# A change to a kernel

A Trainium2 kernel in raw Bass for eight cores. Each change is traced through the code before it is run; then its result is given, and at the end why.

## The inputs

From the reference program:

~~~python
kernel_name = 'mk_seq_postln_d1_jaxref_1024_9dcb24'
def setup_inputs(seed: int = 0):
    np.random.seed(seed)
    _w = jnp.asarray
    def _L0_attn_setup():
        import jax, jax.numpy as jnp
        import numpy as np
        B, S, D = (4, 2048, 1024)
        key = jax.random.key(seed)
        k1, k2 = jax.random.split(key)
        x = jax.random.normal(k1, (B, S, D), dtype=jnp.float32)
        W = jax.random.normal(k2, (2 * D, D), dtype=jnp.float32) * 0.02
        return {'x': x, 'W': W}
    _L0_attn_in = _L0_attn_setup()
    def _L0_ffn_setup():
        import jax, jax.numpy as jnp
        import numpy as np
        DIM = 1024
        def _reference_tuple_inner(x, W_r, W_k, W_v, mu_r, mu_k):
            B, T, C = x.shape
            x_prev = jnp.concatenate([jnp.zeros((B, 1, C), x.dtype), x[:, :-1, :]], axis=1)
            xr = mu_r * x + (1.0 - mu_r) * x_prev
            xk = mu_k * x + (1.0 - mu_k) * x_prev
            r = jax.nn.sigmoid(jnp.einsum('btc,dc->btd', xr, W_r))
            k = jnp.einsum('btc,dc->btd', xk, W_k)
            k_act = jnp.square(jax.nn.relu(k))
            out = r * jnp.einsum('btc,dc->btd', k_act, W_v)
            new_state = x[:, -1, :]
            return (out, new_state)
        key = jax.random.key(seed)
        ks = jax.random.split(key, 6)
        B, T, C = (8, 2048, DIM)
        x = jax.random.normal(ks[0], (B, T, C), dtype=jnp.float32)
        s = 1.0 / np.sqrt(C)
        W_r = jax.random.uniform(ks[1], (C, C), jnp.float32, -s, s)
        W_k = jax.random.uniform(ks[2], (C, C), jnp.float32, -s, s)
        W_v = jax.random.uniform(ks[3], (C, C), jnp.float32, -s, s)
        mu_r = jax.random.uniform(ks[4], (C,), jnp.float32)
        mu_k = jax.random.uniform(ks[5], (C,), jnp.float32)
        return {'x': x, 'W_r': W_r, 'W_k': W_k, 'W_v': W_v, 'mu_r': mu_r, 'mu_k': mu_k}
    _L0_ffn_in = _L0_ffn_setup()
    _d = {
        "L0_attn_x": _L0_attn_in["x"],
        "L0_attn_W": _L0_attn_in["W"],
        "L0_ffn_W_r": _L0_ffn_in["W_r"],
        "L0_ffn_W_k": _L0_ffn_in["W_k"],
        "L0_ffn_W_v": _L0_ffn_in["W_v"],
        "L0_ffn_mu_r": _L0_ffn_in["mu_r"],
        "L0_ffn_mu_k": _L0_ffn_in["mu_k"],
    }
    _x0 = _d["L0_attn_x"]
    _d["L0_attn_x"] = jax.random.normal(jax.random.fold_in(jax.random.key(seed), 1), (8, 2048, 1024), dtype=_x0.dtype)
    del _x0
    return _d
~~~

## The kernel

This version passes the check below. Parts that the changes do not touch are left out, as marked.

~~~python
import contextlib
import itertools
import numpy as np
import concourse.bass as bass
import concourse.mybir as mybir
# ... lines 6 to 11 stand in the diff
S, D = 2048, 1024
NCH = D // 128
NQ = S // 128
EPS = 1e-5
BASE = 16_416
KB = 1024
NST = 5
NROW = 6
STG_B = 513 * 4 + 12
ORDER = [15, 3, 14, 2, 13, 1, 0, 12, 11, 10, 9, 8, 7, 6, 5, 4]
LAST = ORDER[-1]
POS = {q: p for p, q in enumerate(ORDER)}
def build_program():
    nc = bass.Bass("TRN2", target_bir_lowering=False)
    def din(name, shape):
        return nc.dram_tensor(name, shape, F32, kind="ExternalInput").ap()
# ... lines 28 to 35 left out
    x1t_d = nc.dram_tensor("x1t", [D, S + 128], F32, kind="Internal").ap()
    wc_d = nc.dram_tensor("wc", [3, 2, 7, 512, 512], BF16, kind="Internal").ap()
    ka_d = nc.dram_tensor("ka", [D, S], F32, kind="Internal").ap()
    r_d = nc.dram_tensor("r", [S, D], F32, kind="Internal").ap()
    def at(name, shape, dt, off):
        return nc.alloc_sbuf_tensor_at(name, shape, dt, offset=BASE + off, align_bytes=4).ap()
    def hilo(name, n, w, off):
        hi = at(name + "H", [128, n * w], BF16, off).rearrange("p (c w) -> p c w", w=w)
        lo = at(name + "L", [128, n * w], BF16, off + 2 * n * w).rearrange("p (c w) -> p c w", w=w)
        return hi, lo
    oA, oB, oC, oD, oE, oF, oG = 0, 32 * KB, 64 * KB, 96 * KB, 128 * KB, 160 * KB, 176 * KB
    oST = 192 * KB
    oX = oST + NST * STG_B
    oM = oX + 4 * KB
    K = [hilo("K0", 8, 512, oA), hilo("K1", 8, 512, oB), hilo("K2", 8, 512, oC), hilo("K3", 8, 512, oE)]
    V = [hilo("V0", 4, 1024, oA + 16 * KB), hilo("V1", 4, 1024, oB + 16 * KB),
         hilo("V2", 4, 1024, oC + 16 * KB), hilo("V3", 4, 1024, oF)]
    WK, WV = hilo("WK", 8, 1024, oD), hilo("WV", 8, 1024, oE)
    XP = [hilo("XP0", 8, 512, oF), hilo("XP1", 8, 512, oG), hilo("XP2", 8, 512, oF), hilo("XP3", 8, 512, oG)]
    XQ = [hilo("XQ0", 8, 512, oE + 16 * KB), hilo("XQ1", 8, 512, oE),
          hilo("XQ2", 8, 512, oE + 16 * KB), XP[3]]
    STG = [at(f"STG{i}", [128, 513], F32, oST + i * STG_B) for i in range(NST)]
    PROB = at("PROB", [128, 2048], F32, oD)
    PROBS = at("PROBS", [128, 512], F32, oD + 28 * KB)
# ... lines 60 to 70 stand in the diff
    def slots(name, offs):
        return [at(f"{name}{m}", [128, 4096], BF16, o).rearrange("p (h c w) -> p h c w", h=2, w=512)
                for m, o in enumerate(offs)]
    WA = slots("WA", [oE + 16 * KB, oE + 24 * KB, oG + 8 * KB, oF + 8 * KB, oF, oC, oG])
    WB = slots("WB", [oA, oA + 8 * KB, oD + 16 * KB, oA + 24 * KB, oA + 16 * KB, oB + 24 * KB, oD + 8 * KB])
    W = [WA, WB, WA]
    AC = [[(seven(f"AC{b}{p}H", 256, o), seven(f"AC{b}{p}L", 256, o + 3584)) for p, o in enumerate(offs)]
          for b, offs in enumerate([[oD + 24 * KB, oC + 8 * KB, oC + 15 * KB, oC + 22 * KB],
                                    [oE, oE + 7 * KB, oB + 8 * KB, oB + 15 * KB]])]
    TP = [at(f"TP{i}", [128, 1024], F32, o) for i, o in enumerate([oD + 4 * KB, oB, oB + 4 * KB])]
    SU = [at(f"SU{i}", [128, 1024], F32, o) for i, o in enumerate([oX, oD])]
    SN = [at(f"SN{i}", [128, 512], F32, o) for i, o in enumerate([oE + 14 * KB, oC + 29 * KB, oD + 4 * KB])]
    OUT = [at(f"OUT{i}", [128, 512], F32, o) for i, o in enumerate([oD + 6 * KB, oB + 22 * KB, oST + 4 * STG_B])]
    RR = [at(f"RR{i}", [128, 1024], F32, oA + o * KB) for i, o in enumerate([0, 4, 24, 28, 8, 12])]
    X1 = [at(f"X1_{i}", [128, 1024], F32, o)
          for i, o in enumerate([oA + 16 * KB, oA + 20 * KB, oB + 24 * KB, oB + 28 * KB, oD + 8 * KB, oD + 12 * KB])]
    IDN = at("IDN", [128, 128], F32, oM)
    MASK = at("MASK", [128, 128], F32, oM + 512)
    MUR = at("MUR", [128, NCH], F32, oM + 1024)
    MUK = at("MUK", [128, NCH], F32, oM + 1056)
    NEGM = [at(f"NEGM{i}", [128, 1], F32, oM + 1088 + 4 * i) for i in range(3)]
    MX4 = at("MX4", [128, 4], F32, oM + 1104)
    Z4 = [at(f"Z4_{i}", [128, 4], F32, oM + (1120, 1336, 1352)[i]) for i in range(3)]
    ZC = at("ZC", [128, 1], F32, oM + 1136)
    RZ = [at(f"RZ{i}", [128, 1], F32, oM + 1140 + 4 * i) for i in range(2)]
    BN = at("BN", [128, 12], F32, oM + 1152)
    MV = [at(f"MV{i}", [128, 2], F32, oM + 1200 + 8 * i) for i in range(2)]
    VE = [at(f"VE{i}", [128, 1], F32, oM + 1216 + 4 * i) for i in range(2)]
    RS = [at(f"RS{i}", [128, 1], F32, oM + 1224 + 4 * i) for i in range(2)]
    NEGH = at("NEGH", [128, 1], F32, oM + 1232)
    CONST0 = nc.alloc_sbuf_tensor_at("CONST0", [128, 1], F32, offset=BASE + oM + 1236, align_bytes=4)
    nc.const_aps.register(F32, 0.0, CONST0.ap())
    NM = [at(f"NM{i}", [128, 1], F32, oM + 1240 + 4 * i) for i in range(2)]
    NB = [at(f"NB{i}", [128, 1], F32, oM + 1248 + 4 * i) for i in range(2)]
    SM = [at(f"SM{i}", [128, 1], F32, oM + 1256 + 4 * i) for i in range(2)]
    SQ = [at(f"SQ{i}", [128, 1], F32, oM + 1264 + 4 * i) for i in range(2)]
    MUR1 = at("MUR1", [128, NCH], F32, oM + 1272)
    MUK1 = at("MUK1", [128, NCH], F32, oM + 1304)
    ZERO = at("ZERO", [128, 512], F32, oX)
    PS = [nc.alloc_psum_tensor(f"ps{i}", [128, 512], F32).ap() for i in range(8)]
    stack = contextlib.ExitStack()
    def sem(name):
        return stack.enter_context(nc.semaphore(name))
    ld_c = sem("ld_c")
    ld_st = [sem(f"ld_st{i}") for i in range(NST)]
    ld_z, st_x1, st_xt = ([sem(f"{n}{i}") for i in range(2)] for n in ("ld_z", "st_x1", "st_xt"))
    st_zero = sem("st_zero")
    st_w = {o: sem(f"st_w{o // KB}") for o in sorted(set(UNIT_AT))}
    ld_w = [sem(f"ld_w{i}") for i in range(3)]
# ... lines 120 to 125 stand in the diff
    pe_m = {m: sem(f"pe_m{m}") for m in range(1, 8)}
    v_step, v_st, v_p, v_pt = sem("v_step"), sem("v_st"), sem("v_p"), sem("v_pt")
    v_negm, v_z, v_var, v_x1 = sem("v_negm"), sem("v_z"), sem("v_var"), sem("v_x1")
    v_ut, v_w, v_mx, v_ac = sem("v_ut"), sem("v_w"), sem("v_mx"), sem("v_ac")
    v_c = {k: sem(f"v_c{k}") for k in (11, 22, 21, 12)}
    v_u = {k: sem(f"v_u{k}") for k in (2, 3, 4)}
    v_last = sem("v_last")
    v_rm, v_y, v_init = sem("v_rm"), sem("v_y"), sem("v_init")
    a_st, a_p, a_pt, a_exp, a_xt = sem("a_st"), sem("a_p"), sem("a_pt"), sem("a_exp"), sem("a_xt")
    a_w, a_mx, a_ac, a_u1, a_y = sem("a_w"), sem("a_mx"), sem("a_ac"), sem("a_u1"), sem("a_y")
# ... lines 136 to 142 stand in the diff
        c = slice(h * 512, (h + 1) * 512)
        return "st", d[cc * 128:(cc + 1) * 128, c], w[0][:, cc, c], w[1][:, cc, c]
    CH = []
    N = {}
    def add(name, items):
        N[name] = (len(CH), len(CH) + len(items))
        CH.extend(items)
    def unit(u):
        d, p = (fk_d, fr_d, fv_d)[u // 4], u % 4
        add(f"u{u}", [("w", d[c * 128:(c + 1) * 128, h * 512:(h + 1) * 512], u) for c in (p, p + 4) for h in range(2)])
    def mixed(x):
        tt, p = 3 - x % 16 // 4, x % 4
        add(f"m{x}", [("m", x1t_d[c * 128:(c + 1) * 128, tt * 512 + 127:tt * 512 + 640], 2 * x + e)
                      for e, c in enumerate((p + 4, p))])
# ... lines 157 to 180 stand in the diff
        last[i] = n
    def landed(wait, n):
        wait(ld_st[PLACE[n]], 16 * NTH[n])
    n_plain = list(itertools.accumulate(1 if c[0] == "st" else 0 for c in CH))
    def plain(n):
# ... lines 186 to 192 stand in the diff
        return ("V" if (j >= 2) != (tt == 3) else "K"), j % 2, tt
    def G(q):
        return q // 4 + 1
    def first(q):
        return sum(G(p) for p in ORDER[:POS[q]])
    def wid(q, g):
        return min(512, (q + 1) * 128 - g * 512)
    def before(q):
        return ORDER[POS[q] - 1] if POS[q] > 0 else None
    def after(q):
        return ORDER[POS[q] + 1] if POS[q] < 15 else None
    FIRST = [(15, 0), (15, 1), (15, 2), (15, 3), (3, 0)]
    SCORES = {15: [(14, 0), (14, 1)], 3: [(14, 2), (14, 3), (2, 0)], 14: [(13, 0), (13, 1)],
              2: [(13, 2), (13, 3), (1, 0), (0, 0)], 13: [(12, 0), (12, 1)], 1: [(12, 2), (12, 3)],
              0: [(11, 0)], 12: [(11, 1), (11, 2)], LAST: []}
    for q in range(11, LAST, -1):
        SCORES[q] = [(q - 1, g) for g in range(G(q - 1))]
    def ended(blocks):
        return [c for c, g in blocks if g == G(c) - 1]
    def place(q, g):
        w = wid(q, g)
        return PS[g][:, 0:w] if q > 3 else PS[5][:, 0:w] if q == 0 else PS[4][:, 0:w]
# ... lines 215 to 217 left out
    def there(q, g):
        if q == 0:
            return 2
        p = before(q)
        while p is not None and (G(p) <= g or (p > 3) != (q > 3)):
            p = before(p)
        return p
    def stored(wait, units):
        for u in units:
            wait(st_w[UNIT_AT[u]], 32 * UNIT_AT[:u + 1].count(UNIT_AT[u]))
    PTI, NPT, OLDPT, PHI, OLDPH, lastt, lasth = [], [], [], [], [], {}, {}
    for k in range(40):
        i = k % 3 if k < first(11) else k % 2
        j = k % 2 if k < first(7) else 2
        PTI.append(i)
        OLDPT.append(lastt.get(i))
        NPT.append(1 if OLDPT[k] is None else NPT[OLDPT[k]] + 1)
        PHI.append(j)
        OLDPH.append(lasth.get(j))
        lastt[i], lasth[j] = k, k
    def turned(wait, k):
        wait(ld_pt[PTI[k]], 16 * NPT[k])
    def at_once(q):
# ... lines 241 to 248 stand in the diff
        return (3 - n % 8 // 2) * 512
    PROD = {1: (2, 0), 2: (0, 1), 3: (6, 2), 4: (1, 6), 5: (3, 3), 6: (4, 4), 7: (5, 5)}
    ORDER_P = (1, 2, 6, 7, 5, 4, 3)
    QUARTERS = [(i, j, u) for u in range(2) for i, j in ((0, 0), (1, 1), (1, 0), (0, 1))]
    BANKS = (0, 1, 2, 3, 6, 7)
    BANKS8 = (4, 5, 2, 3, 6, 7, 0, 1)
    def bank(n, k):
        t = 7 * n + ORDER_P.index(k)
        return PS[BANKS[t % 6] if t < 14 else BANKS8[(t - 14) % 8]]
# ... lines 258 to 260 left out
    def product_read(wait, n, k):
        if k == 1:
            wait(a_u1, n + 1)
        elif k in (6, 7, 5):
# ... lines 265 to 273 left out
    def pair_free(wait, x):
        if x >= 6:
            wait(v_ac, 2 * (x - 1))
        elif x >= 4:
            wait(pe_s, 40)
        elif x > 0:
            wait(v_ac, 2 * x)
        else:
            wait(v_pt, first(8) + 3)
    def sync_program(sy):
        def store_unit(u):
            sy.wait_ge(v_w, u + 1)
            o, p = unit_out(u), u % 4
            for h in range(2):
                dst = wc_d[u // 4, h, :, p * 128:(p + 1) * 128, :].rearrange("m p w -> p m w")
                sy.dma_start(out=dst, in_=o[h]).then_inc(st_w[UNIT_AT[u]], 16)
        def load(n):
            if OLD[n] is not None:
# ... lines 292 to 296 left out
                else:
                    sy.wait_ge(v_w, old[2] + 1)
            dst = STG[PLACE[n]] if CH[n][0] == "m" else STG[PLACE[n]][:, 0:512]
            sy.dma_start(out=dst, in_=CH[n][1]).then_inc(ld_st[PLACE[n]], 16)
            if OLD[n] is not None and CH[OLD[n]][0] == "w" and OLD[n] + 1 == N[f"u{CH[OLD[n]][2]}"][1]:
                store_unit(CH[OLD[n]][2])
        def load_half(s, m, h, done):
            src = wc_d[s, h, m, :, :].rearrange("(c p) w -> p c w", p=128)
            sy.dma_start(out=W[s][m][:, h], in_=src).then_inc(done, 16)
        def load_slot(s, m, done):
            for h in range(2):
                load_half(s, m, h, done)
# ... lines 309 to 319 left out
        def store_out(o):
            b, (i, j, u) = o // 8, QUARTERS[o % 8]
            t0 = tokens(2 * b) + i * 256
            if b < 4:
                sy.wait_ge(a_ka, o + 1)
                r0 = j * 512 + u * 256
                dst = ka_d[r0:r0 + 256, t0:t0 + 256].rearrange("(t p) s -> p t s", p=128)
                sy.dma_start(out=dst, in_=OUT[o % 3].rearrange("p (t s) -> p t s", s=256)).then_inc(st_o[o % 3], 16)
            else:
                sy.wait_ge(a_sig, o - 32 + 1)
                dst = r_d[t0 + u * 128:t0 + u * 128 + 128, j * 512:(j + 1) * 512]
                sy.dma_start(out=dst, in_=OUT[o % 3]).then_inc(st_o[o % 3], 16)
# ... lines 332 to 353 left out
        for n in range(12):
            load(n)
        sy.dma_start(out=IDN, in_=ident_d).then_inc(ld_c, 16)
# ... lines 357 to 363 stand in the diff
            sy.wait_ge(v_pt, k + 1)
            if OLDPT[k] is not None:
# ... lines 366 to 410 stand in the diff
        for x in (5, 6, 7):
            load_unit(x)
        for b in range(12):
            s = b // 4
            for u in range(2):
                y, t = 4 * b + 4 + 2 * u, 2 * (b - 8) + u
                def refill(y):
                    x = y + 4 if y + 4 < 32 else y + 2
                    if 32 <= x < 48 or y + 4 < 32:
                        if x == 8:
                            for i in range(2):
                                sy.wait_ge(st_xt[i], 16 * 16)
# ... lines 423 to 425 left out
                def store(k):
                    store_out(8 * b + k)
                    if k in (0, 2, 3, 5, 6) and b % 4 < 3:
                        i = 5 * (b % 4) + (0, 2, 3, 5, 6).index(k)
                        if i == 0 and b == 0:
                            sy.wait_ge(pe_pv, 40)
                            sy.wait_ge(pe_s, 40)
                        elif i == 0:
                            sy.wait_ge(pe_m[3], 8)
                        elif i == 10 and b == 2:
# ... lines 436 to 471 left out
    def gpsimd_program(gp):
        done = [0]
        def step(ins):
            ins.then_inc(g_step, 1)
            done[0] += 1
# ... lines 477 to 482 stand in the diff
                if m >= 18:
                    gp.wait_ge(a_y, m - 17)
                step(gp.tensor_scalar(VE[m % 2], SQ[m % 2], 1.0 / D, EPS, op0=ALU.mult, op1=ALU.add))
            else:
                gp.wait_ge(v_var, m + 1 if m < 16 else 17)
            gp.tensor_tensor(RS[m % 2], VE[m % 2], NEGH, op=ALU.pow).then_inc(g_rs, 1)
            if 16 <= m < 31:
                gp.wait_ge(g_rs, m + 1)
                gp.tensor_tensor(NB[m % 2], NM[m % 2], RS[m % 2], op=ALU.mult).then_inc(g_nb, 1)
        def sums(x):
            if x < 32:
                gp.wait_ge(v_mx, 2 * x + 2)
            else:
                gp.wait_ge(ld_t[x % 2], 32 * ((x - 32) // 2 + 1))
            if x < 5:
# ... lines 498 to 504 stand in the diff
                gp.wait_ge(v_ac, 2 * (x - 1))
            a12, a22, a11, a21 = (tp(x)[:, k * 256:(k + 1) * 256] for k in range(4))
            s1, s2, s3, s4 = (su(x)[:, k * 256:(k + 1) * 256] for k in range(4))
            step(gp.tensor_tensor(s1, a21, a22, op=ALU.add))
            gp.tensor_tensor(s3, a11, a21, op=ALU.subtract)
            step(gp.tensor_tensor(s2, s1, a11, op=ALU.subtract))
            gp.tensor_tensor(s4, a12, s2, op=ALU.subtract).then_inc(g_s, 1)
        adds = [0]
        def residual(b, k):
# ... lines 514 to 516 left out
            gp.wait_ge(ld_x1[g % NROW], 16 * (g // NROW + 1))
            adds[0] += 1
            gp.wait_ge(v_rm, adds[0])
            gp.tensor_tensor(X1[g % NROW][:, c], X1[g % NROW][:, c], RR[g % NROW][:, c], op=ALU.add).then_inc(g_add, 1)
        gp.wait_ge(pe_p, 8)
        gp.memset(ZERO, 0.0).then_inc(g_zero, 1)
        gp.wait_ge(g_zero, 1)
        for i in range(2):
            dst = x1t_d[i * 512:(i + 1) * 512, 0:128].rearrange("(c p) s -> p c s", p=128)
            gp.dma_start(out=dst, in_=ZERO.rearrange("p (c s) -> p c s", s=128)).then_inc(st_zero, 16)
        gp.wait_ge(v_init, 1)
        gp.wait_ge(pe_p, 64)
        load_z(ORDER[0])
        load_z(ORDER[1])
        for m, q in enumerate(ORDER):
            x = MIXES[after(q)] if after(q) in MIXES else None
            rstd(m)
            if q == LAST:
                sums(4)
# ... lines 536 to 547 stand in the diff
        for x in range(6, 37):
            sums(x)
        for t in range(8):
# ... lines 551 to 565 left out
    def tensor_program(te):
        def triple(out, a, b, at_first, at_last):
            te.matmul(out, a[0], b[0], start=at_first, stop=False)
            te.matmul(out, a[0], b[1], start=False, stop=False)
            return te.matmul(out, a[1], b[0], start=False, stop=at_last)
        def staged(n):
            te.wait_ge(v_st, plain(n))
        for cc in range(NCH):
            staged(3 * cc + 1)
            for j in range(8):
# ... lines 576 to 578 left out
                mm = triple(PS[j], (WK[0][:, cc, c], WK[1][:, cc, c]),
                            (XP[0][0][:, cc, :], XP[0][1][:, cc, :]), cc == 0, cc == NCH - 1)
                if cc == NCH - 1:
                    mm.then_inc(pe_p, 1)
        for ss in range(2, 16):
            kind, h, tt = proj(ss)
            for cc in range(NCH):
                if ss < 4:
                    staged(N["wv"][0] + 8 * (ss - 2) + cc)
                elif ss % 4 == 0:
                    staged(N[f"x{tt}"][0] + cc)
                for j in range(4):
                    if cc == 0:
                        te.wait_ge(v_p, 4 * (ss - 2) + j + 1)
# ... lines 593 to 600 left out
                    mm = triple(PS[(ss % 2) * 4 + j], a, b, cc == 0, cc == NCH - 1)
                    if cc == NCH - 1:
                        mm.then_inc(pe_p, 1)
        def scores(blocks):
            for q, g in blocks:
                if (q, g) in ((11, 0), (7, 0), (3, 0)):
                    staged(N[{11: "xq2", 7: "xq1b", 3: "xq0"}[q]][1] - 1)
                x = XQ[q // 4]
                c = slice((q % 4) * 128, (q % 4 + 1) * 128)
                w, p = wid(q, g), there(q, g)
                if p is not None:
                    te.wait_ge(a_exp, first(p) + g + 1)
                elif q == 15 and g < 3:
# ... lines 614 to 621 stand in the diff
                mm.then_inc(pe_s, 1)
# ... lines 623 to 641 stand in the diff
            m, w = PROD[k]
            turn = 7 * n + ORDER_P.index(k)
            ps = bank(n, k)
            if 0 in parts:
                if k == 1 and n in (0, 8, 16):
                    te.wait_ge(ld_w[s], 32 * (5 if s == 0 else 7))
                elif k == 6 and u == 0:
                    te.wait_ge(v_ac, 8 * b + 8)
                elif k == 4 and n == 0:
                    te.wait_ge(ld_wg, 32 * 2)
                if turn < 4:
                    te.wait_ge(a_exp, 40)
                elif turn < 6:
                    te.wait_ge(v_z, 16)
                elif turn in (14, 15):
                    te.wait_ge(a_xt, 32)
                else:
                    old = turn - (6 if turn < 14 else 8)
                    product_read(te.wait_ge, old // 7, ORDER_P[old % 7])
            ac = AC[b % 2]
            for t in range(2 if s == 0 else 1):
                for p in parts:
                    if k in (1, 2) and u == 0 and t == 0:
                        te.wait_ge(v_ac, 8 * b + 2 * p + 1)
                    if s == 0:
                        c = slice((2 * u + t) * 128, (2 * u + t + 1) * 128)
                        mm = triple(ps[:, t * 256:(t + 1) * 256], (W[s][w][:, 0, p, c], W[s][w][:, 1, p, c]),
                                    (ac[p][0][:, m, :], ac[p][1][:, m, :]), t + p == 0, t + p == 4)
                    else:
                        c = slice(u * 128, (u + 1) * 128)
                        mm = triple(ps, (ac[p][0][:, m, c], ac[p][1][:, m, c]),
                                    (W[s][w][:, 0, p, :], W[s][w][:, 1, p, :]), p == 0, p == 3)
            if 3 in parts:
                mm.then_inc(pe_m[k], 1)
        te.wait_ge(ld_c, 64)
        scores(FIRST)
        for q in ORDER:
            n = G(q)
            prev = before(q)
# ... lines 681 to 703 stand in the diff
                turned(te.wait_ge, first(q) + g)
                pt = PT[PTI[first(q) + g]]
                w = wid(q, g)
                nj = w // 128
                for j in range(nj):
# ... lines 709 to 711 left out
                    te.matmul(PS[6], ph, vh[:, j, 0:512], start=beg, stop=False)
                    te.matmul(PS[7], ph, vh[:, j, 512:1024], start=beg, stop=False)
                    te.matmul(PS[6], ph, vl[:, j, 0:512], start=False, stop=False)
                    te.matmul(PS[7], ph, vl[:, j, 512:1024], start=False, stop=False)
                    te.matmul(PS[6], pl, vh[:, j, 0:512], start=False, stop=end)
# ... lines 717 to 723 stand in the diff
                for k in ORDER_P:
                    product(2 * b + u, k, (3,) if b == u == 0 and k in (1, 2) else (0, 1, 2, 3))
                    if b == 0 and u == 0 and k == 5:
                        flip_x(LAST, 0)
                        flip_x(LAST, 1)
    def vector_program(ve):
# ... lines 730 to 741 left out
        def low_p(ss):
            kind, h, tt = proj(ss)
            for j in range(4):
                ve.wait_ge(a_p, 4 * ss + j + 1)
                ps = PS[(ss % 2) * 4 + j]
                if kind == "K":
                    minus(K[tt][1][:, 4 * h + j, :], K[tt][0][:, 4 * h + j, :], ps).then_inc(v_p, 1)
                else:
                    c = slice(h * 512, (h + 1) * 512)
                    minus(V[tt][1][:, j, c], V[tt][0][:, j, c], ps).then_inc(v_p, 1)
# ... lines 752 to 756 left out
        def weight_1(u):
# ... lines 758 to 761 left out
            if u > 0:
                ve.wait_ge(v_w, u)
# ... lines 764 to 773 left out
        def weight_2(u):
# ... lines 775 to 779 left out
            minus(flat(ol, 5, 7), flat(oh, 5, 7), UT).then_inc(v_w, 1)
        def weight_unit(u):
            weight_1(u)
            weight_2(u)
# ... lines 784 to 786 left out
        low_p(0)
        low_p(1)
        low_st(34, 40)
        low_p(2)
        low_st(40, 48)
        weight_unit(0)
# ... lines 793 to 818 stand in the diff
        def row_max(q, g):
            w = wid(q, g)
            ve.wait_ge(pe_s, first(q) + g + 1)
            if g == G(q) - 1:
# ... lines 823 to 825 left out
        def neg_max(q):
            ve.reduce_max(NEGM[POS[q] % 3], MX4[:, 0:G(q)], axis=AX.X, negate=True).then_inc(v_negm, 1)
        def low_p_t(q, g):
            k, w = first(q) + g, wid(q, g)
# ... lines 830 to 832 left out
        def inv_sum(q):
            ve.wait_ge(a_exp, first(q) + G(q))
            step(ve.reduce_sum(ZC, Z4[POS[q] % 3][:, 0:G(q)], axis=AX.X))
            step(ve.tensor_scalar_mul(ZC, ZC, 2.0))
            step(ve.reciprocal(RZ[POS[q] % 2], ZC))
# ... lines 838 to 843 left out
        def normal(m, buf):
            ve.wait_ge(g_rs, m + 1)
            return ve.tensor_scalar(buf, buf, MV[m % 2][:, 0:1], RS[m % 2],
                                    op0=ALU.subtract, op1=ALU.mult)
        def attn_rows(q):
            m = POS[q]
            ve.wait_ge(ld_z[m % 2], 16 * (m // 2 + 1))
            ve.wait_ge(pe_pv, first(q) + G(q))
# ... lines 852 to 856 left out
        def attn_stats(q):
            ve.wait_ge(v_z, POS[q] + 1)
# ... lines 859 to 876 left out
        def low_probs(q, a, b):
            for g in range(a, min(b, G(q))):
# ... lines 879 to 884 left out
        for q in ORDER:
            prev, nxt = before(q), after(q)
            early = nxt is not None and nxt not in ended(SCORES[q])
            if prev is not None:
                attn_rows(prev)
                attn_stats(prev)
# ... lines 891 to 900 stand in the diff
                        low_st(*half("xq2", 0, 4))
                if c in ended([(c, g)]):
                    neg_max(c)
            if q == 13:
                low_st(*half("xq2", 4, 8))
            if q == LAST:
                normal(POS[prev], Z[POS[prev] % 2]).then_inc(v_x1, 1)
            if prev in MIXES:
                low_unit(MIXES[prev])
            if nxt is not None and not early:
# ... lines 911 to 918 stand in the diff
                low_probs(nxt, at_once(nxt), 2)
        gated = [0]
        def add_up(out, a, ps, count):
# ... lines 922 to 937 left out
        def quarter(b, k):
# ... lines 939 to 943 left out
            elif 3 <= o < 67:
                ve.wait_ge(st_o[o % 3], 16 * (o // 3))
            elif o >= 67:
# ... lines 947 to 970 left out
        for b in range(12):
            for u in range(2):
                n, k, y = 2 * b + u, 4 * u, 4 * b + 4 + 2 * u
                if n == 0:
# ... lines 975 to 978 left out
                    normal(15, Z[1]).then_inc(v_x1, 1)
# ... lines 980 to 1019 left out
    def scalar_program(sc):
        def high_st(a, b):
            for n in range(a, b):
                landed(sc.wait_ge, n)
                sc.copy(CH[n][2], STG[PLACE[n]][:, 0:512]).then_inc(a_st, 1)
        def high_p(ss):
            kind, h, tt = proj(ss)
            for j in range(4):
                sc.wait_ge(pe_p, 4 * ss + j + 1)
                ps = PS[(ss % 2) * 4 + j]
                if kind == "K":
                    sc.copy(K[tt][0][:, 4 * h + j, :], ps).then_inc(a_p, 1)
                else:
                    sc.copy(V[tt][0][:, j, h * 512:(h + 1) * 512], ps).then_inc(a_p, 1)
        def flat(t, a, b):
            return t[:, a:b, :].rearrange("p m w -> p (m w)")
# ... lines 1036 to 1043 stand in the diff
                sc.copy(oh[:, m, :], STG[PLACE[n + k]][:, 0:512]).then_inc(a_w, 1)
            for h in range(2):
                sc.wait_ge(v_ut, 2 * u + h + 1)
                sc.copy(flat(oh, 3 + 2 * h, 5 + 2 * h), UT).then_inc(a_w, 1)
        sc.wait_ge(v_init, 1)
        sc.copy(SM[0], NEGH)
        high_st(0, 34)
        high_p(0)
        high_p(1)
        high_st(34, 40)
        high_p(2)
        high_st(40, 48)
        weight_unit(0)
# ... lines 1057 to 1088 stand in the diff
            w = wid(q, g)
            if g == 0:
                sc.wait_ge(v_negm, POS[q] + 1)
            p = there(q, g)
            if p is not None:
                sc.wait_ge(v_pt, first(p) + g + 1)
            sc.activation(out=prob(q, g), in_=place(q, g), func=AF.Exp, bias=NEGM[POS[q] % 3], scale=1.0,
                          accum_out=Z4[POS[q] % 3][:, g:g + 1]).then_inc(a_exp, 1)
        def high_p_t(q, g):
            k, w = first(q) + g, wid(q, g)
            sc.wait_ge(a_exp, k + 1)
            if OLDPH[k] is not None:
                turned(sc.wait_ge, OLDPH[k])
            if k == first(7):
# ... lines 1103 to 1112 stand in the diff
            for e, n in enumerate(range(*N[f"m{x}"])):
                cc = x % 4 + 4 * (1 - e)
                landed(sc.wait_ge, n)
                sc.activation(out=tp(x)[:, e * 512:(e + 1) * 512], in_=STG[PLACE[n]][:, 1:513],
                              func=AF.Identity, scale=mu[:, cc:cc + 1]).then_inc(a_mx, 1)
        def high_pieces(x):
            b, p = x // 4, x % 4
            if x == 0:
                turned(sc.wait_ge, first(7) - 1)
                turned(sc.wait_ge, first(7) - 2)
            elif x == 1:
                sc.wait_ge(pe_pv, first(8) + 3)
            elif x == 4:
                sc.wait_ge(pe_s, 40)
            elif x == 7:
                sc.wait_ge(pe_pv, 40)
            elif b >= 2 and p == 0:
# ... lines 1130 to 1134 left out
            sc.copy(flat(AC[b % 2][p][0], 0, 3), tp(x)[:, 0:768]).then_inc(a_ac, 1)
        def high_sums(x):
            sc.wait_ge(g_s, x + 1)
            sc.copy(flat(AC[x // 4 % 2][x % 4][0], 3, 7), su(x)).then_inc(a_ac, 1)
# ... lines 1139 to 1142 left out
        def high_probs(q, a, b):
            for g in range(a, min(b, G(q))):
                high_p_t(q, g)
        def softmax(blocks, nxt):
            chunks = ended(blocks)
            if nxt is not None and nxt not in chunks:
                high_probs(nxt, 0, 2)
            for c in chunks:
                for g in range(G(c)):
                    expo(c, g)
                    if c == nxt and g == min(1, G(c) - 1):
                        high_probs(c, 0, at_once(c))
        softmax(FIRST, 15)
        for q in ORDER:
            prev = before(q)
# ... lines 1158 to 1185 stand in the diff
                high_pieces(MIXES[q])
        scale(4)
        scale(5)
        def copy_u1(n):
# ... lines 1190 to 1192 left out
            sc.copy(SN[0], bank(n, 1)).then_inc(a_u1, 1)
        def finish(b, k):
# ... lines 1195 to 1202 left out
            elif b < 8:
# ... lines 1204 to 1283 left out
~~~

## The check

Each version is built for the chip and then run in the instruction-level simulator with its race detector on. The run must end, and the outputs must be finite and agree with the reference within bounds. A version can fail by a data race, a semaphore race, a deadlock, NaN or inf, wrong values, a read of memory that it has not written, or a refusal by the build. The simulator fills memory that was never written with NaN and refuses most reads of bytes that still belong to an earlier tile.

## Change 1, to the kernel above

~~~diff
--- before.py
+++ after.py
@@ -6,6 +6,7 @@
 from concourse.bass_utils import run_bass_kernel_spmd
 F32 = mybir.dt.float32
 BF16 = mybir.dt.bfloat16
+U16 = mybir.dt.uint16
 AF = mybir.ActivationFunctionType
 ALU = mybir.AluOpType
 AX = mybir.AxisListType
@@ -60,11 +61,14 @@
     PH = [at(f"PH{i}", [128, 1024], BF16, o) for i, o in enumerate([oD + 24 * KB, oD + 26 * KB, oST + 4 * STG_B])]
     PT = [at(f"PT{i}", [128, 1024], BF16, o) for i, o in enumerate([oD + 8 * KB, oD + 10 * KB, oD + 30 * KB])]
     Z = [at(f"Z{i}", [128, 1024], F32, oD + 12 * KB + i * 4 * KB) for i in range(2)]
+    ZP = [at(f"ZP{i}", [128, 1024], U16, oX + i * 2 * KB) for i in range(2)]
+    ZT = at("ZT", [128, 1024], U16, oST + 4 * STG_B)
     XTS = [at(f"XTS{i}", [128, 512], F32, oD + 20 * KB + i * 2 * KB) for i in range(2)]
     UT = at("UT", [128, 1024], F32, oX)
     def seven(name, w, off):
         return at(name, [128, 7 * w], BF16, off).rearrange("p (m w) -> p m w", w=w)
-    UNIT_AT = [oC, oC + 16 * KB, oC, oC + 16 * KB, oC, oC + 16 * KB, oG, oC + 16 * KB, oG, oF, oE + 16 * KB, oG]
+    UNIT_AT = [oC, oC + 16 * KB, oC, oC + 16 * KB, oC, oC + 16 * KB,
+               oG, oC + 16 * KB, oC + 16 * KB, oG, oF, oE + 16 * KB]
     UO = {o: (seven(f"UO{o}H", 512, o), seven(f"UO{o}L", 512, o + 7 * KB)) for o in sorted(set(UNIT_AT))}
     def unit_out(u):
         return UO[UNIT_AT[u]]
@@ -120,6 +124,7 @@
     ld_wg = sem("ld_wg")
     ld_t = [sem(f"ld_t{i}") for i in range(2)]
     ld_pt = [sem(f"ld_pt{i}") for i in range(3)]
+    ld_zt = sem("ld_zt")
     st_o = [sem(f"st_o{i}") for i in range(3)]
     ld_r, ld_x1, st_y = ([sem(f"{n}{i}") for i in range(NROW)] for n in ("ld_r", "ld_x1", "st_y"))
     pe_p, pe_s, pe_t, pe_pv = sem("pe_p"), sem("pe_s"), sem("pe_t"), sem("pe_pv")
@@ -136,7 +141,7 @@
     a_re, a_ka, a_sig = sem("a_re"), sem("a_ka"), sem("a_sig")
     a_sm, a_nm, a_sq = sem("a_sm"), sem("a_nm"), sem("a_sq")
     g_rs, g_nb, g_s, g_add = sem("g_rs"), sem("g_nb"), sem("g_s"), sem("g_add")
-    g_step, g_zero = sem("g_step"), sem("g_zero")
+    g_step, g_zero, g_zp = sem("g_step"), sem("g_zero"), sem("g_zp")
     def xs(tt, cc, x):
         return "st", x0_d[cc * 128:(cc + 1) * 128, tt * 512:(tt + 1) * 512], x[0][:, cc, :], x[1][:, cc, :]
     def ws(d, h, cc, w):
@@ -157,24 +162,23 @@
     add("first", [y for cc in range(NCH) for y in (xs(0, cc, XP[0]), ws(wk_d, 0, cc, WK), ws(wk_d, 1, cc, WK))])
     add("wv", [ws(wv_d, h, cc, WV) for h in range(2) for cc in range(NCH)])
     add("x1", [xs(1, cc, XP[1]) for cc in range(NCH)])
-    unit(0)
-    unit(1)
+    for u in range(5):
+        unit(u)
     add("x2", [xs(2, cc, XP[2]) for cc in range(NCH)])
-    for u in range(2, 9):
+    for u in range(5, 10):
         unit(u)
     add("x3", [xs(3, cc, XP[3]) for cc in range(NCH)])
-    unit(9)
     unit(10)
+    unit(11)
     add("xq0", [xs(0, cc, XQ[0]) for cc in range(NCH)])
     add("xq2", [xs(2, cc, XQ[2]) for cc in range(NCH)])
-    unit(11)
     add("xq1a", [xs(1, cc, XQ[1]) for cc in range(4)])
     add("xq1b", [xs(1, cc, XQ[1]) for cc in range(4, 8)])
     for x in range(32):
         mixed(x)
     PLACE, NTH, OLD, last = [], [], [], {}
     for n in range(len(CH)):
-        i = n % NST if n < N["m0"][0] else (n - N["m0"][0]) % 4
+        i = n % NST if n < N["xq2"][0] else (n - N["xq2"][0]) % 4
         PLACE.append(i)
         OLD.append(last.get(i))
         NTH.append(1 if OLD[n] is None else NTH[OLD[n]] + 1)
@@ -186,7 +190,7 @@
         return n_plain[n]
     def half(name, a, b):
         return N[name][0] + a, N[name][0] + b
-    CASTS = {11: N["xq1a"], 10: N["xq1b"]}
+    CASTS = {12: N["xq1a"], 11: N["xq1b"]}
     MIXES = {ORDER[11 + x]: x for x in range(4)}
     def proj(ss):
         tt, j = ss // 4, ss % 4
@@ -241,8 +245,7 @@
         return 2 if q > 7 or q < 4 else 1
     def t_x(q, i):
         return 2 * POS[q] + i
-    def t_bank(q, i):
-        return PS[5] if q == 15 else PS[4 + i]
+    BY_DMA = 8
     def stage(n):
         return n // 8
     def tokens(n):
@@ -357,7 +360,7 @@
         sy.dma_start(out=MASK, in_=mask_d).then_inc(ld_c, 16)
         sy.dma_start(out=MUR, in_=mur_d).then_inc(ld_c, 16)
         sy.dma_start(out=MUK, in_=muk_d).then_inc(ld_c, 16)
-        for n in range(12, N["xq2"][0] + 5):
+        for n in range(12, N["xq2"][0] + 4):
             load(n)
         def turn(q, g):
             k, w = first(q) + g, wid(q, g)
@@ -366,45 +369,66 @@
                 sy.wait_ge(pe_pv, OLDPT[k] + 1)
             sy.dma_start_transpose(out=PT[PTI[k]][:, 0:2 * w].rearrange("p (c s) -> p c s", s=128),
                                    in_=PH[PHI[k]][:, 0:2 * w]).then_inc(ld_pt[PTI[k]], 16)
+        def turn_rows(q, i):
+            sy.wait_ge(g_zp, t_x(q, i) + 1)
+            if t_x(q, i) > 0:
+                sy.wait_ge(a_xt, t_x(q, i))
+            sy.dma_start_transpose(out=ZT.rearrange("p (c s) -> p c s", s=128), in_=ZP[i]).then_inc(ld_zt, 16)
         def loads(a, b):
             for n in range(a, b):
                 load(n)
         for q in ORDER:
             for g in range(G(q)):
                 if (q, g) == (13, 3):
-                    loads(*half("xq2", 5, 8))
+                    loads(*half("xq2", 4, 8))
+                if (q, g) in ((14, 3), (13, 3)):
+                    turn_rows(before(q), 0)
+                elif (q, g) == (12, 1):
+                    turn_rows(13, 1)
+                elif (q, g) == (12, 3):
+                    turn_rows(1, 0)
+                    turn_rows(1, 1)
                 elif (q, g) == (11, 2):
-                    loads(N["xq1a"][0] + 1, N["xq1b"][0] + 1)
+                    turn_rows(0, 1)
                     sy.wait_ge(pe_pv, first(12) + 4)
                     load_half(0, 4, 0, ld_w[0])
                 elif (q, g) == (10, 2):
-                    loads(*half("xq1b", 1, 4))
+                    load_half(0, 3, 0, ld_w[0])
                 turn(q, g)
-            if q == 0:
-                loads(N["u11"][0], N["xq1a"][0] + 1)
+            if q in (3, 2):
+                turn_rows(before(q), 0)
+            if q in (3, 14, 2, 13):
+                turn_rows(before(q), 1)
+            elif q == 0:
+                turn_rows(13, 0)
+                loads(*N["xq1a"])
+            elif q == 12:
+                turn_rows(0, 0)
             elif q == 11:
+                turn_rows(12, 0)
+                loads(*N["xq1b"])
                 load_half(0, 4, 1, ld_w[0])
+                turn_rows(12, 1)
             elif q == 10:
-                load_slot(0, 3, ld_w[0])
+                load_half(0, 3, 1, ld_w[0])
+                stored(sy.wait_ge, range(12))
+                load_slot(0, 6, ld_wg)
             elif q == 9:
-                sy.wait_ge(pe_s, first(8) + 3)
-                load_slot(0, 0, ld_w[0])
+                load_slot(0, 2, ld_wg)
                 for i in range(2):
                     sy.wait_ge(st_xt[i], 16 * (POS[11] + 1))
                 sy.wait_ge(st_zero, 32)
                 load_unit(0)
                 load_unit(1)
             elif q == 8:
-                load_slot(0, 1, ld_w[0])
+                load_slot(0, 0, ld_w[0])
             elif q == 7:
                 load_unit(2)
-                load_slot(0, 5, ld_w[0])
+                load_slot(0, 1, ld_w[0])
             elif q == 6:
                 load_unit(3)
-                stored(sy.wait_ge, range(12))
-                load_slot(0, 6, ld_wg)
+                load_slot(0, 5, ld_w[0])
             elif q == 5:
-                load_slot(0, 2, ld_wg)
                 for i in range(2):
                     sy.wait_ge(st_xt[i], 16 * (POS[7] + 1))
                 load_unit(4)
@@ -477,6 +501,12 @@
             gp.wait_ge(g_step, done[0])
         def load_z(q):
             gp.dma_start(out=Z[POS[q] % 2], in_=xtok_d[q * 128:(q + 1) * 128, :]).then_inc(ld_z[POS[q] % 2], 16)
+        def store_x1t(m):
+            q = ORDER[m]
+            for i in range(2):
+                gp.wait_ge(a_xt, 2 * m + i + 1)
+                dst = x1t_d[i * 512:(i + 1) * 512, (q + 1) * 128:(q + 2) * 128].rearrange("(c p) s -> p c s", p=128)
+                gp.dma_start(out=dst, in_=XTS[i].rearrange("p (c s) -> p c s", s=128)).then_inc(st_xt[i], 16)
         def rstd(m):
             if 16 <= m < 31:
                 gp.wait_ge(a_sq, m - 15)
@@ -498,7 +528,7 @@
                 if x > 0:
                     gp.wait_ge(v_ac, 2 * x)
                 else:
-                    gp.wait_ge(v_w, 12)
+                    gp.wait_ge(ld_zt, 16 * 2 * BY_DMA)
             elif x == 5:
                 gp.wait_ge(v_pt, 40)
             else:
@@ -536,12 +566,23 @@
                 sums(5)
             gp.wait_ge(v_x1, m + 1)
             gp.dma_start(out=x1_d[q * 128:(q + 1) * 128, :], in_=Z[m % 2]).then_inc(st_x1[m % 2], 16)
-            for i in range(2):
-                gp.wait_ge(a_xt, 2 * m + i + 1)
-                dst = x1t_d[i * 512:(i + 1) * 512, (q + 1) * 128:(q + 2) * 128].rearrange("(c p) s -> p c s", p=128)
-                gp.dma_start(out=dst, in_=XTS[i].rearrange("p (c s) -> p c s", s=128)).then_inc(st_xt[i], 16)
+            if m < BY_DMA:
+                if m > 0:
+                    gp.wait_ge(ld_zt, 32 * m)
+                for i in range(2):
+                    words = Z[m % 2][:, i * 512:(i + 1) * 512].bitcast(U16).rearrange("p (s w) -> p w s", w=2)
+                    gp.tensor_copy(ZP[i][:, 0:512], words[:, 1, :])
+                    gp.tensor_copy(ZP[i][:, 512:1024], words[:, 0, :]).then_inc(g_zp, 1)
+                if m > 0:
+                    store_x1t(m - 1)
+            else:
+                if m == BY_DMA:
+                    store_x1t(m - 1)
+                store_x1t(m)
             if m < 14:
                 gp.wait_ge(st_x1[m % 2], 16 * (m // 2 + 1))
+                if m < BY_DMA:
+                    gp.wait_ge(g_zp, 2 * m + 2)
                 load_z(ORDER[m + 2])
             if x is not None:
                 sums(x)
@@ -614,8 +655,6 @@
                     te.wait_ge(v_p, 60)
                 else:
                     te.wait_ge(v_p, 64)
-                if q < 2:
-                    te.wait_ge(a_xt, t_x(3, 1 - q) + 1)
                 for dc in range(NCH):
                     mm = triple(place(q, g), (x[0][:, dc, c], x[1][:, dc, c]),
                                 (K[g][0][:, dc, 0:w], K[g][1][:, dc, 0:w]), dc == 0, dc == NCH - 1)
@@ -623,19 +662,13 @@
         def flip_x(q, i):
             e = t_x(q, i)
             te.wait_ge(v_x1, POS[q] + 1)
-            if e == 0:
-                te.wait_ge(v_p, 64)
-            elif e == 1:
-                te.wait_ge(a_xt, 1)
-            elif q == 3 and i == 0:
-                te.wait_ge(a_exp, first(2) + 1)
-            elif q == 14:
+            if POS[q] == BY_DMA:
                 te.wait_ge(a_exp, first(1 - i) + 1)
             else:
                 te.wait_ge(a_xt, e - 1)
             for j in range(4):
                 c = i * 512 + j * 128
-                mm = te.transpose(t_bank(q, i)[:, j * 128:(j + 1) * 128], Z[POS[q] % 2][:, c:c + 128], IDN)
+                mm = te.transpose(PS[4 + i][:, j * 128:(j + 1) * 128], Z[POS[q] % 2][:, c:c + 128], IDN)
             mm.then_inc(pe_t, 1)
         def product(n, k, parts=(0, 1, 2, 3)):
             s, u, b = stage(n), n % 2, n // 2
@@ -681,23 +714,10 @@
             if q == LAST:
                 product(0, 1, (0, 1, 2))
                 product(0, 2, (0, 1, 2))
-            elif q == 3:
-                scores(SCORES[q][0:2])
-                flip_x(15, 0)
-                scores(SCORES[q][2:])
-            elif q == 13:
-                for i in range(2):
-                    scores(SCORES[q][i:i + 1])
-                    flip_x(14, i)
-            elif q in (0, 12):
-                scores(SCORES[q][0:1])
-                flip_x(13 if q == 0 else 1, 0)
-                flip_x(13 if q == 0 else 1, 1)
-                scores(SCORES[q][1:])
             else:
                 scores(SCORES[q])
             for g in range(n):
-                if g == n - 1 and q < 15 and n > 1:
+                if g == n - 1 and POS[q] > BY_DMA:
                     flip_x(prev, 0)
                 if g == 0 and q < 15:
                     te.wait_ge(v_z, POS[q])
@@ -717,7 +737,7 @@
                     mm = te.matmul(PS[7], pl, vh[:, j, 512:1024], start=False, stop=end)
                     if j == nj - 1:
                         mm.then_inc(pe_pv, 1)
-                    if g == n - 1 and j == 0 and (n > 1 or q == 3) and q < 15:
+                    if g == n - 1 and j == 0 and POS[q] > BY_DMA:
                         flip_x(prev, 1)
         for b in range(12):
             for u in range(2):
@@ -793,26 +813,27 @@
         low_p(3)
         weight_unit(1)
         low_p(4)
+        weight_unit(2)
+        low_p(5)
+        weight_unit(3)
+        weight_unit(4)
+        low_p(6)
         low_st(*N["x2"])
-        low_p(5)
-        weight_unit(2)
-        weight_unit(3)
-        low_p(6)
-        weight_unit(4)
+        weight_unit(5)
         low_p(7)
-        weight_unit(5)
         weight_unit(6)
+        weight_unit(7)
         low_p(8)
-        weight_unit(7)
+        weight_unit(8)
         low_p(9)
-        weight_unit(8)
+        weight_unit(9)
         low_p(10)
         low_st(*N["x3"])
         low_p(11)
-        weight_unit(9)
+        weight_unit(10)
         low_p(12)
         low_p(13)
-        weight_unit(10)
+        weight_unit(11)
         low_p(14)
         low_st(*N["xq0"])
         low_p(15)
@@ -891,10 +912,10 @@
             inv_sum(q)
             for i, (c, g) in enumerate(SCORES[q]):
                 row_max(c, g)
-                if i == 0 and prev is not None:
-                    normal(POS[prev], Z[POS[prev] % 2]).then_inc(v_x1, 1)
                 if i == 0:
                     low_probs(q, 2, 4)
+                    if prev is not None:
+                        normal(POS[prev], Z[POS[prev] % 2]).then_inc(v_x1, 1)
                     if early:
                         low_probs(nxt, 0, 2)
                     if q == 13:
@@ -911,8 +932,6 @@
                 low_probs(nxt, 0, at_once(nxt))
             if q in CASTS:
                 low_st(*CASTS[q])
-            if q == 12:
-                weight_unit(11)
             if q in MIXES:
                 mix(MIXES[q])
             if nxt is not None:
@@ -1036,8 +1055,6 @@
         def weight_unit(u):
             n = N[f"u{u}"][0]
             oh = unit_out(u)[0]
-            if u == 11:
-                sc.wait_ge(pe_s, first(12) + 4)
             stored(sc.wait_ge, [v for v in range(u) if UNIT_AT[v] == UNIT_AT[u]][-1:])
             for m, k in enumerate((0, 2, 3)):
                 landed(sc.wait_ge, n + k)
@@ -1057,32 +1074,33 @@
         high_p(3)
         weight_unit(1)
         high_p(4)
+        weight_unit(2)
+        high_p(5)
+        weight_unit(3)
+        weight_unit(4)
+        high_p(6)
         high_st(*N["x2"])
-        high_p(5)
-        weight_unit(2)
-        weight_unit(3)
-        high_p(6)
-        weight_unit(4)
+        weight_unit(5)
         high_p(7)
-        weight_unit(5)
         weight_unit(6)
+        weight_unit(7)
         stored(sc.wait_ge, [4])
         high_p(8)
-        weight_unit(7)
+        weight_unit(8)
         high_p(9)
-        weight_unit(8)
-        stored(sc.wait_ge, [7])
+        weight_unit(9)
+        stored(sc.wait_ge, [8])
         high_p(10)
-        stored(sc.wait_ge, [8])
+        stored(sc.wait_ge, [9])
         high_st(*N["x3"])
         high_p(11)
-        weight_unit(9)
-        stored(sc.wait_ge, [9])
+        weight_unit(10)
+        stored(sc.wait_ge, [10])
         high_p(12)
         high_p(13)
-        weight_unit(10)
+        weight_unit(11)
         high_p(14)
-        stored(sc.wait_ge, [10])
+        stored(sc.wait_ge, [11])
         high_st(*N["xq0"])
         high_p(15)
         def expo(q, g):
@@ -1103,10 +1121,16 @@
                 sc.wait_ge(v_st, plain(N["xq1b"][1] - 1))
             sc.copy(PH[PHI[k]][:, 0:w], prob(q, g)).then_inc(a_pt, 1)
         def rows_t(q, i):
-            sc.wait_ge(pe_t, t_x(q, i) + 1)
-            if q < 15:
+            if POS[q] > 0:
                 sc.wait_ge(st_xt[i], 16 * POS[q])
-            sc.copy(XTS[i], t_bank(q, i)).then_inc(a_xt, 1)
+            if POS[q] < BY_DMA:
+                sc.wait_ge(ld_zt, 16 * (t_x(q, i) + 1))
+                words = XTS[i].bitcast(U16).rearrange("p (s w) -> p w s", w=2)
+                sc.copy(words[:, 1, :], ZT[:, 0:512])
+                sc.copy(words[:, 0, :], ZT[:, 512:1024]).then_inc(a_xt, 1)
+            else:
+                sc.wait_ge(pe_t, t_x(q, i) - 2 * BY_DMA + 1)
+                sc.copy(XTS[i], PS[4 + i]).then_inc(a_xt, 1)
         def scale(x):
             mu = MUK if x < 16 else MUR
             pair_free(sc.wait_ge, x)
@@ -1158,28 +1182,30 @@
             high_probs(q, 2, 4)
             if prev in MIXES:
                 high_sums(MIXES[prev])
-            if q == 3:
-                rows_t(15, 0)
-            elif q in (13, 0, 12):
-                for i in range(2):
-                    rows_t({13: 14, 0: 13, 12: 1}[q], i)
+            if q == 12:
+                rows_t(13, 1)
+            elif q == 11:
+                rows_t(0, 1)
             softmax(SCORES[q], after(q))
             if q == 13:
                 sc.wait_ge(pe_s, first(0) + 1)
                 high_st(*N["xq2"])
             if q in MIXES:
                 scale(MIXES[q])
-            if G(q) > 1 and q < 15:
+            if q == 0:
+                rows_t(13, 0)
+            elif q == 12:
+                rows_t(1, 0)
+                rows_t(1, 1)
+            elif q not in (15, 1):
                 rows_t(prev, 0)
                 rows_t(prev, 1)
-            elif q == 3:
-                rows_t(15, 1)
-            if q == 11:
+            if q == 12:
                 sc.wait_ge(pe_s, first(12) + 4)
             if q in CASTS:
                 high_st(*CASTS[q])
             if q == 12:
-                weight_unit(11)
+                rows_t(0, 0)
             if q != LAST:
                 high_probs(after(q), at_once(after(q)), 2)
             if q in MIXES:
~~~

### Trace

1. Hunks in order.
- U16 is added. ZP[0..1] sit at oX (2 KB each, the bytes of UT, ZERO and SU0). ZT sits at oST+4*STG_B (the bytes of STG4, PH2, OUT2).
- UNIT_AT: units 8 to 11 move to oC+16K, oG, oF, oE+16K.
- Semaphores ld_zt and g_zp are added.
- CH order: units 0-4, x2, units 5-9, x3, units 10-11, xq0, xq2, xq1a, xq1b. PLACE uses four slots from xq2 on. CASTS shift to q=12 and 11.
- t_bank goes; BY_DMA = 8.
- Sync: turn_rows is placed among turn(q,g); loads of xq and of W slots move.
- GpSimd: splits Z into ZP and delays store_x1t by one row for m<8.
- TensorE: flips only for POS>=8. VectorE: normal comes after low_probs(q,2,4); weight units reordered.
- ScalarE: units reordered, rows_t reads ZT for POS<8.

2. Numbers. POS: 15→0, 3→1, 14→2, 2→3, 13→4, 1→5, 0→6, 12→7, 11→8. first: 15→0, 3→4, 14→5, 2→9, 13→10, 1→14, 0→15, 12→16, 11→20, 10→23, 7→32. CH: x2 68-75, u5 76, x3 96-103, u10 104, u11 108-111, xq0 112-119, xq2 120-127, xq1a 128, xq1b 132, m0 136.

3. Is the u16 round trip correct? GpSimd puts `words[:, 1, :]` (high halves) in ZP[:,0:512] and low halves in 512:1024. The DMA transpose gives ZT[p, c*128+s] = ZP[s, c*128+p], so blocks 0-3 are high halves in the (c s) order of XTS, and ScalarE writes them to `words[:, 1, :]`. Integers below 65536 are exact in fp32. The transpose is 2-byte, 128 partitions, into SBUF, issued from SP, as the Trainium skill's DMA page on DMA transpose requires; all transposes stay on the one SP stream. Values close.

4. Who owned ZT and ZP before? Item 119 is the last in STG4 (120 onward uses %4). Its low_st precedes every `normal` on VectorE, and g_zp follows v_x1. UT's last reader is weight_unit(11), also before `normal`. SU0 is first written in sums(0), behind `gp.wait_ge(ld_zt, 16 * 2 * BY_DMA)` = 256, all sixteen turns. PH2 starts at k=32, after every ZT read on ScalarE and behind `sc.wait_ge(v_st, plain(N["xq1b"][1] - 1))`; VectorE raises that v_st behind the a_st of the xq1b casts, which follow those reads. Closed.

5. Unit places. Unit 8 at oC+16K is stored before high_p(10) writes V2; unit 9 at oG before x3 enters XP3; unit 10 at oF comes after high_p(11) (pe_p 48, XP2 read) and is stored before high_p(12) writes V3; unit 11 at oE+16K comes after high_p(13) (pe_p 56, WV read) and is stored before xq0. Store triggers: u7 ends at 87, stored at load 92; loads 88-91 wait on items 83-86 only, so no cycle. u11 ends at 111, stored at load 116 < 124. Closed.

6. PSUM. Scores (0,0) go to PS5 without an a_xt wait now. No flip has used PS4 or PS5 by then; (3,0) has no `there`, so it waited v_p 64. The first flip, q=11, waits a_exp first(1)+1 for PS4 and first(0)+1 for PS5. pe_t for POS 8 is t_x-16+1 = 1. Closed.

7. Order of turn_rows on sync: (15,0)(15,1) after q=3; (3,0) before turn(14,3), (3,1) after; (14,0)(14,1) after q=2; (2,0) before turn(13,3), (2,1) after; (13,0) after q=0; (13,1) before turn(12,1); (1,0)(1,1) before turn(12,3); (0,0) after 12; (0,1) before turn(11,2); (12,0)(12,1) after 11. t_x runs 0..15 in order, as rows_t does on ScalarE. Each waits `a_xt >= t_x(q,i)`, the previous row copy.

8. First trips for cycles. turn_rows(15,0): g_zp 1 needs v_x1 1, from VectorE at q=3 after row_max(14,2); no later turn is needed. turn_rows(3,0) before turn(14,3): g_zp 3 needs `normal` after low_probs(14,2,4); high_p_t(14,3) is k=8, PH0, whose old user is k=6, turn(14,1), already issued. It needs a_xt 2, from the end of ScalarE's q=3. Closes.

9. Middle trip, q=13. Before turn(13,3): load(124) waits for item 120 cast; ScalarE reaches high_st(xq2) after softmax, where high_probs(1,0,2) is k=14, PH0, old k=12, turn(13,2), issued. turn_rows(2,0) needs a_xt 6, from q=2. turn_rows(2,1) comes after turn(13,3). Closes.

10. Trip (12,3): can the pair turn_rows(1,0), turn_rows(1,1) both pass before turn(12,3)? turn_rows(1,0) needs g_zp 11 and a_xt 10. a_xt 10 is rows_t(13,1), which ScalarE runs at q=12 before softmax. Passes. turn_rows(1,1) has t_x = 11, so it waits a_xt >= 11. Count of rows_t: 15, 3, 14, 2 give 8, (13,0) 9, (13,1) 10, and the 11th is rows_t(1,0). In ScalarE's code rows_t(1,0) stands after `softmax(SCORES[q], after(q))` for q=12.

11. What does that softmax need? SCORES[12] = [(11,1),(11,2)], G(11)=3, so chunks = [11], and nxt = 11 is in chunks. After expo(11,0) and expo(11,1), `if c == nxt and g == min(1, G(c) - 1)` calls `high_probs(c, 0, at_once(c))`; at_once(11) = 2 because 11 > 7. That runs high_p_t(11,0), k=20, and high_p_t(11,1), k=21. PHI for k<32 is k%2: k=20 waits for turn 18 = turn(12,2), already issued. k=21 uses PH1, last used by k=19, so `turned(sc.wait_ge, OLDPH[k])` waits for turn 19 = turn(12,3): ld_pt[19%3 = 1] >= 16*NPT[19], with users 1,4,7,10,13,16,19, so 112. Only turn 19 supplies the seventh.

12. The circle: sync cannot issue turn(12,3) before turn_rows(1,1) passes; that waits a_xt 11, ScalarE's rows_t(1,0); ScalarE is held in high_p_t(11,1) on the landing of turn(12,3). Could another increment free it? a_xt comes from rows_t on ScalarE, whose stream is in order and stopped; ld_pt[1] comes from turn on sync, also stopped. No timing avoids it. In the earlier pairs at (14,3) and (13,3) only i=0 stands before the last turn, which is why those pass.

13. Remaining places. turn_rows(0,1) before turn(11,2) needs a_xt 13, rows_t(0,0), at the end of ScalarE's q=12 after casts of xq1a; the pe_s 20 wait there protects K3 at oE. WA6 at oG is loaded after pe_pv 20, past the last XQ3 read. Both close, but execution does not reach them.

14. Ranking. No race, uninitialised read or illegal operand was found ahead of q=12. The cycle of step 12 holds on every schedule, so the run should stop in the attention phase with sync on a_xt 11 and ScalarE on ld_pt1. Forecast: deadlock.

Verdict before the run: it deadlocks (chance of passing: 4 in 100).

### Result

The version deadlocked.

~~~text
DeadlockException: Deadlock detected!
simulate(): machine quiescent with 5 timeline(s) still parked — deadlock:
  Core 0: SP waits for ACT, ACT waits for SP.
  Core 0: SP is stuck at I-584 (EventSemaphore, just before kernel.py:376): a_xt (Sem187) is 10 and must be >= 11. ACT I-11353 (TensorCopy, kernel.py:1130) would add 1, but comes 7 instructions after I-11346, where ACT is stuck; 21 more instructions would add to it.
  Core 0: ACT is stuck at I-11346 (EventSemaphore, just before kernel.py:1122): ld_pt1 (Sem125) is 96 and must be >= 112. SP I-588 (DmaTransposeAnt, kernel.py:370) would add 16, but comes 4 instructions after I-584, where SP is stuck; 10 more instructions would add to it.
  Core 0: DVE is stuck at I-9419 (EventSemaphore, just before kernel.py:756): a_pt (Sem185) is 21 and must be >= 22. ACT I-11347 (TensorCopy, kernel.py:1122) would add 1, but comes 1 instruction after I-11346, where ACT is stuck; 18 more instructions would add to it.
  Core 0: PL is stuck at I-1285 (EventSemaphore, just before kernel.py:574): ld_zt (Sem127) is 176 and must be >= 192. SP I-585 (DmaTransposeAnt, kernel.py:376) would add 16, but comes 1 instruction after I-584, where SP is stuck; 4 more instructions would add to it.
  Core 0: PE is stuck at I-4628 (EventSemaphore, just before kernel.py:732): ld_pt1 (Sem125) is 96 and must be >= 112. SP I-588 (DmaTransposeAnt, kernel.py:370) would add 16, but comes 4 instructions after I-584, where SP is stuck; 10 more instructions would add to it.
~~~

## Trying a fix

Step 12 found this circle: SP at I-584 holds a_xt 10 of 11, ACT at I-11346 holds ld_pt1 96 of 112. The line at fault is `turn_rows(1, 1)` ahead of `turn(12, 3)`. It must follow that turn, yet still precede `turn_rows(0, 0)`.

~~~diff
--- before.py
+++ after.py
@@ -388,5 +388,4 @@
                 elif (q, g) == (12, 3):
                     turn_rows(1, 0)
-                    turn_rows(1, 1)
                 elif (q, g) == (11, 2):
                     turn_rows(0, 1)
@@ -404,4 +403,5 @@
                 loads(*N["xq1a"])
             elif q == 12:
+                turn_rows(1, 1)
                 turn_rows(0, 0)
             elif q == 11:
~~~

`turn(12, 3)` now waits for no row copy above a_xt 10, so ld_pt1 reaches 112 and ScalarE goes on to `rows_t(1, 0)`. The sixteen row turns keep their order and counts. At (11, 2) the wait is a_xt 13, met by `rows_t(0, 0)` before row 11's high parts. The new risk is a fault in the moved W loads or first flips, which the run never reached. Their waits seem to close, so a pass is likely. Chance of passing: 85 in 100.

The patched version passed the check.

The pass confirms that the run ends with `turn_rows(1, 1)` later, and that step 13's places close; it was not run on a chip. The patch cures the fault, giving up one row turn ahead of `turn(12, 3)`. "It must follow that turn" is too strong: `rows_t(1, 0)` before the softmax also breaks the circle by the printed order (not run). "before row 11's high parts" holds for k = 22; k = 20 and 21 come earlier.

## Why change 1 failed

The rule comes from the code: SP and ScalarE each run in order, so a wait placed ahead of a turn may rest only on instructions that ScalarE reaches without that turn. Before the change SP's turns had no row turns among them; the rows were flipped by TensorE.

A chip would hang too: the Trainium skill's page on debugging hangs names unsatisfiable semaphore waits as a cause, and these two waits exclude each other on every timing.

The trace in hindsight. The forecast was right, and steps 10 to 12 decided it.

Step 12 has one false reason: "only i=0 stands before the last turn, which is why those pass". With i=1 there as well, no such cycle would close. At q = 14, before `rows_t(3, 0)`, ScalarE takes k = 7 and 8 in `high_probs(q, 2, 4)`, which need turns 5 and 6, and k = 9 in the softmax, whose PH1 was last used by k = 7. At q = 13, before `rows_t(2, 0)`, it takes k = 12 and 13, which need turns 10 and 11, and k = 14 in the softmax, whose PH0 was last used by k = 12. All of these turns are already issued when SP would wait. The case at q = 12 differs because k = 21 needs k = 19, the turn being held back.

The failing run stopped before step 13's places; the patched version passed through them, so both close as the step says. Steps 5 and 9 lean on `load`, part of which is left out.

To carry over. When DMA turns are inserted into an in-order queue between the turns of a shared double buffer, find for each inserted wait which instructions its producer engine must pass first, and check that none of them needs a turn still behind that wait. This rule comes from the code and the message.
